# A change to a kernel

A Trainium2 kernel in raw Bass. Each change is traced through the code before it is run; then its result is given, and at the end why.

## The inputs

From the reference program:

~~~python
kernel_name = 'mk_macaron_d2_jaxref_r8_5f0de3'
~~~

The reference program's inputs, by name, type and shape:

~~~text
L0_attn_tokens: float32 [4, 512, 128]
L0_attn_norm_w: float32 [128]
L0_attn_Wq: float32 [128, 1024]
L0_attn_Wkv: float32 [128, 2048]
L0_attn_Wout: float32 [1024, 128]
L0_attn_Wg: float32 [128, 16]
L0_ffn_W1: float32 [512, 128]
L0_ffn_b1: float32 [512]
L0_ffn_W2: float32 [128, 512]
L0_ffn_b2: float32 [128]
L1_attn_ln_gamma: float32 [128]
L1_attn_ln_beta: float32 [128]
L1_attn_w_qkv: float32 [3072, 128]
L1_attn_w_out: float32 [128, 1024]
L1_attn_b_out: float32 [128]
L1_ffn_Wg: float32 [128, 8]
L1_ffn_bg: float32 [8]
L1_ffn_W1: float32 [8, 128, 512]
L1_ffn_W2: float32 [8, 512, 128]
L1_ffn_W3: float32 [8, 128, 512]
~~~

## The kernel

This version passes the check below. Parts that the changes do not touch are left out, as marked.

~~~python
import math
from contextlib import ExitStack
import concourse.bass as bass
from concourse import mybir
from concourse.bass import ds
F32 = mybir.dt.float32
F16 = mybir.dt.float16
BF16 = mybir.dt.bfloat16
I32 = mybir.dt.int32
U32 = mybir.dt.uint32
ALU = mybir.AluOpType
ACT = mybir.ActivationFunctionType
AX = mybir.AxisListType
PHASES = ("ffn", "attn0", "ffn", "moe", "attn1", "moe")
def macaron_block(nc: bass.Bass, ins, out, phases):
    tokens = ins["L0_attn_tokens"]
    NB, SEQ, D = tokens.shape
    P = 128
    TOK = NB * SEQ
    NT = TOK // P
    TPB = SEQ // P
    CH = 512
    NCH = TOK // CH
    TPC = CH // P
    INNER = ins["L0_attn_Wq"].shape[1]
    HEADS = ins["L0_attn_Wg"].shape[1]
    DH = INNER // HEADS
    PAIRS = HEADS // 2
    ITEMS = NB * PAIRS
    DFF = ins["L0_ffn_W1"].shape[0]
    FB = DFF // P
    EXPERTS, _, H = ins["L1_ffn_W1"].shape
    HB = H // P
    TOPK = 2
    PARTS = 2
    HNT = NT // PARTS
    HCH = NCH // PARTS
    HT = (TOPK * TOK // PARTS + EXPERTS * (P - 1)) // P
    ETILES = PARTS * HT
    W_UP = 64.0
    LN_EPS = 1e-5
    RMS_EPS = 2.0 ** -23
    Q_UP = W_UP * DH ** -0.5
    EXP_LIFT = 4.0
    NEG = -1e30
    assert (P, CH, 2 * DH, TPC, TPB, HB) == (128, 512, 128, 4, 4, 4) and D == P
    ctx = ExitStack()
    with ctx:
        def sb(name, shape, dt):
            return ctx.enter_context(nc.sbuf_tensor(name, shape, dt))
        def sem(name):
            return ctx.enter_context(nc.semaphore(name))
        X = sb("X", [P, NT, D], F32)
        XN = sb("XN", [P, NT, D], F32)
        XTh = sb("XTh", [P, TOK], F16)
        XTl = sb("XTl", [P, TOK], F16)
        T32 = sb("T32", [P, CH], F32)
        ident = sb("ident", [P, P], F32)
        identh = sb("identh", [P, P], F16)
        mask_qk = sb("mask_qk", [P, CH], F32)
        tri = sb("tri", [P, 3, P], F16)
        lift = sb("lift", [P, 1], F32)
        ones32 = sb("ones32", [P, P], F32)
        onesh = sb("onesh", [P, P], F16)
        sel = sb("sel", [P, P], F16)
        before = sb("before", [P, P], F16)
        neghalf = sb("neghalf", [P, NT], F32)
        bst = sb("bst", [P, NT, 6], F32)
        mv = sb("mv", [P, NT, 2], F32)
        rstd = sb("rstd", [P, NT], F32)
        shift = sb("shift", [P, NT], F32)
        pw = sb("pw", [P, 2, NT], F32)
        b1t = sb("b1t", [P, FB, P], F16)
        unit = sb("unit", [P, P], F16)
        b2h = sb("b2h", [P, D], F32)
        bout = sb("bout", [P, D], F32)
        normw = sb("normw", [P, 1], F32)
        gamma = sb("gamma", [P, 1], F32)
        beta = sb("beta", [P, 1], F32)
        bgate = sb("bgate", [P, EXPERTS], F32)
        F1 = sb("F1", [P, FB, P], F16)
        F2 = sb("F2", [P, FB, D], F16)
        fsm = sb("fsm", [P, 2, 4], F32)
        WQh = sb("WQh", [P, INNER], F16)
        WQl = sb("WQl", [P, INNER], F16)
        WKh = sb("WKh", [P, INNER], F16)
        WKl = sb("WKl", [P, INNER], F16)
        WVh = sb("WVh", [P, INNER], F16)
        WVl = sb("WVl", [P, INNER], F16)
        WOh = sb("WOh", [P, PAIRS, D], F16)
        WOl = sb("WOl", [P, PAIRS, D], F16)
        WGh = sb("WGh", [P, HEADS], F16)
        WGl = sb("WGl", [P, HEADS], F16)
        gates = sb("gates", [P, NT, HEADS], F32)
        E1h = sb("E1h", [P, EXPERTS, H], F16)
        E1l = sb("E1l", [P, EXPERTS, H], F16)
        E3h = sb("E3h", [P, EXPERTS, H], F16)
        E3l = sb("E3l", [P, EXPERTS, H], F16)
        E2h = sb("E2h", [P, EXPERTS, HB, D], F16)
        E2l = sb("E2l", [P, EXPERTS, HB, D], F16)
        RGh = sb("RGh", [P, EXPERTS], F16)
        RGl = sb("RGl", [P, EXPERTS], F16)
        wg_in = sb("wg_in", [P, HEADS + EXPERTS], F32)
        logits = sb("logits", [P, NT, EXPERTS], F32)
        top8 = sb("top8", [P, NT, 8], F32)
        idx8 = sb("idx8", [P, NT, 8], U32)
        iota_e = sb("iota_e", [P, HNT, EXPERTS], F32)
        upto = sb("upto", [P, EXPERTS, EXPERTS], F32)
        row_no = sb("row_no", [P, P], F16)
        tile_no = sb("tile_no", [P, HT], F16)
        token_1 = sb("token_1", [P, HNT], F16)
        pad_row = sb("pad_row", [P, ETILES], F32)
        stage = sb("stage", [P, 2, 4 * H], F32)
        ARENA = 22320
        GRING = 3
        XRING = 4
        YRING = 4
        arena = sb("arena", [P, ARENA], F32)
        used = [0]
        def carve(shape, dt):
            size = math.prod(shape)
            words = size if dt in (F32, I32, U32) else size // 2
            at = used[0]
            used[0] += words
            assert used[0] <= ARENA, used[0]
            v = arena[:, at:at + words]
            if dt != F32:
                v = v.bitcast(dt)
            names = "abcdef"[:len(shape)]
            if len(shape) > 1:
                v = v.rearrange(f"p ({' '.join(names)}) -> p {' '.join(names)}",
                                **{c: s for c, s in zip(names, shape)})
            return v
        used[0] = 9248
        HH_0 = carve([2, FB, CH], F16)
        HL_0 = carve([2, FB, CH], F16)
        f_in = carve([2, FB, P], F32)
        f_low = carve([2, FB, P], F32)
        used[0] = 0
        HH_1 = carve([FB, CH], F16)
        HL_1 = carve([FB, CH], F16)
        RING = 4
        QKh = carve([RING, 2, CH], F16)
        QKl = carve([RING, 2, CH], F16)
        VH = carve([RING, TPB, 2, DH + 2], F16)
        VL = carve([RING, TPB, 2, DH], F16)
        PCOLS = 1280
        P32 = carve([2, PCOLS], F32)
        PH = carve([2, 2, PCOLS], F16)
        PL = carve([2, 2, PCOLS], F16)
        NM = carve([2, CH], F16)
        MX = carve([TPB, 2, DH], F16)
        O32 = carve([TPB, 2, DH], F32)
        tri_2 = QKl[:, RING - 1, 0, 0:3 * P].rearrange("p (a b) -> p a b", a=3)
        OTh = carve([CH], F16)
        OTl = carve([CH], F16)
        osc = carve([2, 2, TPB], F32)
        masked = carve([2, CH], BF16)
        MX_DONE = (0, 2, 6, 8)
        TRI_AT = (0, DH - 2, 2 * (DH - 2))
        TRI_W = (DH - 2, DH - 2, P - 2 * (DH - 2))
        BIG = 60000.0
        used[0] = 18224
        Yt = carve([NCH, TOPK, TPC, D], F32)
        used[0] = 18224
        in_row = carve([TOPK * HNT, P], F16)
        in_tile = carve([TOPK * HNT, 4, HT], F16)
        sorted_ps = carve([2, HT], F32)
        row_f = carve([4, HT], F32)
        wrow = carve([HT], F32)
        at_i = carve([2, TOPK, HNT], I32)
        at_h = carve([2, TOPK, HNT], F16)
        wh_r = carve([2, TOPK, HNT], F16)
        tile_h = carve([TOPK, HNT], F16)
        idxf = carve([TOPK, HNT], F32)
        hot = carve([TOPK, HNT, EXPERTS], F32)
        hoth = carve([HNT, EXPERTS], F16)
        prod = carve([TOPK, HNT, EXPERTS], F32)
        first = carve([TOPK, HNT], F32)
        wts = carve([4, HNT], F32)
        posf = carve([TOPK, HNT], F32)
        posi = carve([TOPK, HNT], I32)
        cnt_i = carve([2, EXPERTS], I32)
        cnt = carve([4, EXPERTS], F32)
        cum = carve([EXPERTS, EXPERTS], F32)
        tile_e8 = carve([HT, EXPERTS], F32)
        tile_e = carve([2, 64], F32)
        assert used[0] <= ARENA - 1024
        used[0] = ARENA - 1024
        YS = carve([YRING, D], F32)
        tile_ei = carve([64], I32)
        row_i = carve([2, ETILES], I32)
        wup = carve([ETILES], F32)
        used[0] = 2048
        XG = carve([XRING, D], F32)
        XTt = carve([2, 2, P], F16)
        SA = carve([2, H], F32)
        G32 = carve([2, H], F32)
        GH = carve([GRING, HB, P], F16)
        used[0] = 8256
        GL = carve([GRING, HB, P], F16)
        ps = ctx.enter_context(nc.psum_tensor("ps", [P, 8, CH], F32))
        x_rows = [nc.dram_tensor("x_rows0", (HCH * CH, D), F32).ap(),
                  nc.dram_tensor("x_rows1", (HCH * CH, D), F32).ap()]
        y_rows = nc.dram_tensor("y_rows", (TOPK * TOK + ETILES * P, D), F32).ap()
        s_x_in = [sem("x_in0"), sem("x_in1"), sem("x_in2"), sem("x_in3")]
        s_small_in = sem("small_in")
        s_b1_in = sem("b1_in")
        s_b1_set = sem("b1_set")
        s_f_in = sem("f_in")
        s_wa_in = [sem("wa_in0"), sem("wa_in1"), sem("wa_in2"), sem("wa_in3"), sem("wa_in4")]
        s_e_in = [sem("e_in0"), sem("e_in1")]
        s_w1_in = sem("w1_in")
        s_out_done = sem("out_done")
        s_const_pool = sem("const_pool")
        s_dve_step = sem("dve_step")
        s_pool_step = sem("pool_step")
        s_f_abs = sem("f_abs")
        s_f_sum = sem("f_sum")
        s_f_tern = sem("f_tern")
        s_f_tp = sem("f_tp")
        s_f_got = sem("f_got")
        s_wa_hi = sem("wa_hi")
        s_wa_lo = sem("wa_lo")
        s_e_up = sem("e_up")
        s_lo_pool = sem("lo_pool")
        s_w_tp = sem("w_tp")
        s_w_hi = sem("w_hi")
        s_w_lo = sem("w_lo")
        s_ln_mv = sem("ln_mv")
        s_ln_rstd = sem("ln_rstd")
        s_ln_xn = sem("ln_xn")
        s_ln_tp = sem("ln_tp")
        s_ln_hi = sem("ln_hi")
        s_ln_lo = sem("ln_lo")
        s_up_ps = sem("up_ps")
        s_h_hi = sem("h_hi")
        s_h_lo = sem("h_lo")
        s_dn_ps = sem("dn_ps")
        s_x_based = sem("x_based")
        s_x_ffn = sem("x_ffn")
        s_x_att = sem("x_att")
        s_x_half = sem("x_half")
        s_x_moe = sem("x_moe")
        s_g_ps = sem("g_ps")
        s_g_exp = sem("g_exp")
        s_g_one = sem("g_one")
        s_q_ps = sem("q_ps")
        s_k_ps = sem("k_ps")
        s_q_hi = sem("q_hi")
        s_k_hi = sem("k_hi")
        s_q_lo = sem("q_lo")
        s_k_lo = sem("k_lo")
        s_v_ps = sem("v_ps")
        s_v_hi = sem("v_hi")
        s_v_lo = sem("v_lo")
        s_att_set = sem("att_set")
        s_tri_set = sem("tri_set")
        s_mx_set = sem("mx_set")
        s_mx_ps = sem("mx_ps")
        s_mx_red = sem("mx_red")
        s_nm_ps = sem("nm_ps")
        s_nm_sb = sem("nm_sb")
        s_st_ps = sem("st_ps")
        s_ex_p = sem("ex_p")
        s_ph_act = sem("ph_act")
        s_ph_pool = sem("ph_pool")
        s_ph_last = sem("ph_last")
        s_pl_last = sem("pl_last")
        s_pl = sem("pl")
        s_av_ps = sem("av_ps")
        s_o_f = sem("o_f")
        s_o_ev = sem("o_ev")
        s_ot_ps = sem("ot_ps")
        s_oth_sb = sem("oth_sb")
        s_otl_sb = sem("otl_sb")
        s_op_ps = sem("op_ps")
        s_r_ps = sem("r_ps")
        s_r_lg = sem("r_lg")
        s_r_exp = sem("r_exp")
        s_r_hot = sem("r_hot")
        s_r_rank = sem("r_rank")
        s_r_tile = sem("r_tile")
        s_r_row = sem("r_row")
        s_r_sum = sem("r_sum")
        s_r_index = sem("r_index")
        s_r_home = sem("r_home")
        s_r_wset = sem("r_wset")
        s_r_wsum = sem("r_wsum")
        s_r_weight = sem("r_weight")
        s_x_rows = [sem("x_rows0"), sem("x_rows1")]
        s_xg_in = [sem("xg_in0"), sem("xg_in1"), sem("xg_in2"), sem("xg_in3")]
        s_t_ps = sem("t_ps")
        s_t_hi = sem("t_hi")
        s_t_lo = sem("t_lo")
        s_a_ps = sem("a_ps")
        s_b_ps = sem("b_ps")
        s_a_sb = sem("a_sb")
        s_g32_rdy = sem("g32_rdy")
        s_gt_ps = sem("gt_ps")
        s_g_hi = sem("g_hi")
        s_g_lo = sem("g_lo")
        s_y_ps = sem("y_ps")
        s_y_sb = sem("y_sb")
        s_y_out = [sem("y_out0"), sem("y_out1"), sem("y_out2"), sem("y_out3")]
        s_y_got = [sem("y_got0"), sem("y_got1"), sem("y_got2"), sem("y_got3")]
        def moved(m, slot, t):
            return 16 * (m * ((ETILES + XRING - 1 - slot) // XRING) + (t + XRING - 1 - slot) // XRING)
        def stepper(eng, chain):
            n = [0]
            def step(ins):
                n[0] += 1
                ins.then_inc(chain, 1)
                eng.wait_ge(chain, n[0])
            return step
        assert phases == PHASES
        wq0 = ins["L0_attn_Wq"]
        wkv0 = ins["L0_attn_Wkv"]
        wout0 = ins["L0_attn_Wout"].rearrange("(c p) n -> p c n", p=P)
        wqkv1 = ins["L1_attn_w_qkv"].rearrange("(c p) d -> p c d", p=P)
        wout1 = ins["L1_attn_w_out"]
        def staged(i):
            return stage[:, i // 2, (i % 2) * INNER:(i % 2 + 1) * INNER]
        heads = [(wq0, staged(0), WQh[:], WQl[:], Q_UP),
                 (wkv0[:, 0:INNER], staged(1), WKh[:], WKl[:], W_UP),
                 (wkv0[:, INNER:], staged(2), WVh[:], WVl[:], W_UP),
                 (wout0, staged(3).rearrange("p (c n) -> p c n", c=PAIRS), WOh[:], WOl[:], W_UP)]
        experts = []
        for w, h, l in (("L1_ffn_W1", E1h, E1l), ("L1_ffn_W3", E3h, E3l)):
            for e in range(0, EXPERTS, 4):
                experts.append((ins[w][e:e + 4].rearrange("e p h -> p e h"), h[:, e:e + 4, :], l[:, e:e + 4, :]))
        for e in range(0, EXPERTS, 4):
            experts.append((ins["L1_ffn_W2"][e:e + 4].rearrange("e (c p) d -> p e c d", p=P),
                            E2h[:, e:e + 4].rearrange("p e c d -> p e (c d)"),
                            E2l[:, e:e + 4].rearrange("p e c d -> p e (c d)")))
        def quarter(q):
            i, e = q // 4, q % 4
            return stage[:, i % 2, e * H:(e + 1) * H], experts[i][1][:, e], experts[i][2][:, e]
        NORM_ORDER = ((0, 0), (0, 1), (0, 2), (0, 3), (1, 0), (1, 1), (1, 2), (1, 3), (2, 0), (3, 0), (2, 1), (3, 1),
                      (2, 2), (2, 3), (3, 2), (3, 3), (4, 0), (4, 1), (4, 2), (4, 3), (5, 0), (5, 1), (5, 2), (5, 3))
        NORM_NO = {nc_: i + 1 for i, nc_ in enumerate(NORM_ORDER)}
        TP_BANK = {(0, 0): 2, (0, 1): 3, (0, 2): 2, (0, 3): 3, (1, 0): 2, (2, 3): 7, (3, 2): 7, (3, 3): 7, (4, 0): 7,
                   (5, 3): 7}
        NORM_IN_ATTENTION = (1, 4)
        RANK_BANK, SUM_BANK, WEIGHT_BANK = (0, 6), (3, 7), (2, 6)
        STATS = ({3: (1, 1), 6: (1, 2), 8: (1, 3), 11: (2, 0), 18: (3, 0), 19: (2, 1), 26: (3, 1), 27: (2, 2)},
                 {3: (4, 1), 6: (4, 2), 8: (4, 3), 11: (5, 0), 19: (5, 1), 27: (5, 2)})
        FILL = ({1: ("down", 0, 3), 2: ("gate", 0, 0), 5: ("turn", 1, 1), 6: ("gate", 0, 1), 8: ("turn", 1, 2), 9: ("gate", 0, 2),
                 10: ("turn", 1, 3), 11: ("gate", 0, 3), 13: ("turn", 2, 0), 18: ("down", 1, 0), 20: ("turn", 3, 0),
                 21: ("turn", 2, 1), 26: ("down", 1, 1), 27: ("route", 0, 0), 28: ("turn", 3, 1), 29: ("route", 0, 1),
                 30: ("turn", 2, 2)},
                {5: ("turn", 4, 1), 8: ("turn", 4, 2), 10: ("turn", 4, 3), 13: ("turn", 5, 0), 14: ("route", 1, 0),
                 21: ("turn", 5, 1), 22: ("route", 1, 1), 29: ("turn", 5, 2), 30: ("route", 1, 2)})
        for c in range(3):
            for k in range(FB):
                FILL[0][14 + 8 * c + k + c // 2] = ("up", c, k)
        def fill(a, t):
            return FILL[a].get(t, (None, None, None))
        def fill_read(a, t):
            kind, n, c = fill(a, t)
            if kind == "turn":
                return s_ln_lo, NORM_NO[n, c]
            if kind == "up":
                return s_h_lo, NCH * FB + FB * n + c + 1
            if kind == "down":
                return s_x_ffn, NCH * n + c + 1
            if kind == "gate":
                return s_g_exp, c + 1
            return s_r_lg, NCH * n + c + 1
        def tp_bank(n, c):
            return TP_BANK.get((n, c), 1)
        def up_bank(f, c, k):
            if f == 0:
                return (6, 7, 3, 5)[k] if c == NCH - 1 else (6, 7, 0, 1)[k]
            return 6 + k % 2 if c == NCH - 1 else 1
        def dn_bank(f, c):
            return (4, 5, 4, 1)[c] if f == 0 else (6 if c >= 2 else 1)
        def gate_bank(c):
            return 1
        def route_bank(m, c):
            return 6 if c == NCH - 1 or (m, c) == (0, 2) else 1
        def quarters(t):
            return (t - 2,) if 2 <= t < 26 else ()
        def late_k(a, t):
            p, m, s, v, o = items(t)
            return p is not None and s is not None and not fill(a, t)[0]
        def hidden(f, c, k):
            u = NCH * FB * f + FB * c + k
            if f == 0:
                return u, HH_0[:, c % 2, k, :], HL_0[:, c % 2, k, :]
            return u, HH_1[:, k, :], HL_1[:, k, :]
        def halves(f, c):
            return (HH_0[:, c % 2], HL_0[:, c % 2]) if f == 0 else (HH_1, HL_1)
        LAGS = (0, 1, 2, 3, 4)
        TURNS = ITEMS + LAGS[-1]
        def items(t):
            return tuple(t - lag if 0 <= t - lag < ITEMS else None for lag in LAGS)
        def seq_of(j):
            return j // PAIRS
        def run_items(body):
            for t in range(TURNS):
                body(t)
        MAX_UNITS = (((3, 0),), ((2, 0), (0, 3 * P)), ((1, 0),))
        EXP_UNITS = (((0, 0),), ((1, 0), (3, 3 * P)), ((2, 0),))
        UNIT_AT = (0, CH, 2 * CH)
        UNIT_W = (CH, CH, 2 * P)
        KEY_AT = {k: UNIT_AT[u] + at for u, unit in enumerate(EXP_UNITS) for k, at in unit}
        TLAGS = (0, 1, 2, 3)
        OUT_LAG = 8
        def run_tiles(m, stages, carried):
            for t in range(ETILES + TLAGS[-1]):
                for f, lag in zip(stages, TLAGS):
                    if f is not None and 0 <= t - lag < ETILES:
                        f(t - lag, ETILES * m + t - lag)
                carried(m, t)
        def second_weights(i):
            bank = ps[:, 6 + i % 2, :]
            if i < 6:
                h_, l_, up = ((WQh, WQl, Q_UP), (WKh, WKl, W_UP), (WVh, WVl, W_UP))[i // 2]
                c = CH * (i % 2)
                return h_[:, c:c + CH], l_[:, c:c + CH], bank, up
            c = 4 * (i - 6)
            return WOh[:, c:c + 4], WOl[:, c:c + 4], bank.rearrange("p (c n) -> p c n", c=4), W_UP
        block = ctx.enter_context(nc.Block())
        @block.sync
        def _(sp):
            small = ((normw[:], ins["L0_attn_norm_w"].rearrange("(p a) -> p a", a=1)),
                     (gamma[:], ins["L1_attn_ln_gamma"].rearrange("(p a) -> p a", a=1)),
                     (beta[:], ins["L1_attn_ln_beta"].rearrange("(p a) -> p a", a=1)),
                     (b2h[:], ins["L0_ffn_b2"].partition_broadcast(P)),
                     (bout[:], ins["L1_attn_b_out"].partition_broadcast(P)),
                     (bgate[:], ins["L1_ffn_bg"].partition_broadcast(P)))
            sp.dma_start(f_in[:, 0], ins["L0_ffn_W1"].rearrange("(c p) d -> p c d", p=P)).then_inc(s_f_in, 16)
            sp.dma_start(f_in[:, 1], ins["L0_ffn_W2"].rearrange("p (c f) -> p c f", c=FB)).then_inc(s_f_in, 16)
            x_in = tokens.rearrange("b (t p) d -> p (b t) d", p=P)
            for c in range(1, NCH):
                sp.dma_start(X[:, TPC * c:TPC * (c + 1), :], x_in[:, TPC * c:TPC * (c + 1), :]).then_inc(s_x_in[c], 16)
            for dst, src in small:
                sp.dma_start(dst, src, allow_slow_non_contiguous=True).then_inc(s_small_in, 16)
            for i, (src, dst, _, _, _) in enumerate(heads):
                sp.dma_start(dst, src).then_inc(s_wa_in[i], 16)
            sp.dma_start(wg_in[:, 0:HEADS], ins["L0_attn_Wg"]).then_inc(s_wa_in[4], 16)
            sp.dma_start(wg_in[:, HEADS:HEADS + EXPERTS], ins["L1_ffn_Wg"]).then_inc(s_wa_in[4], 16)
            for i, (src, hi, lo) in enumerate(experts):
                if i == 0:
                    sp.wait_ge(s_wa_lo, 2)
                elif i == 1:
                    sp.wait_ge(s_lo_pool, 2)
                else:
                    sp.wait_ge(s_lo_pool, 2 + 4 * (i - 1))
                if len(src.shape) == 4:
                    dst = stage[:, i % 2, :].rearrange("p (e c d) -> p e c d", e=4, c=HB)
                else:
                    dst = stage[:, i % 2, :].rearrange("p (e h) -> p e h", e=4)
                sp.dma_start(dst, src).then_inc(s_e_in[i % 2], 16)
            sp.wait_ge(s_lo_pool, 2 + 4 * len(experts))
            flat = stage[:].rearrange("p a b -> p (a b)")
            sp.dma_start(flat[:, 0:3 * INNER].rearrange("p (c d) -> p c d", d=D), wqkv1).then_inc(s_w1_in, 16)
            sp.dma_start(flat[:, 3 * INNER:4 * INNER], wout1).then_inc(s_w1_in, 16)
            def moe(n, m):
                for c in range(NCH):
                    sp.wait_ge(s_ln_xn, NORM_NO[n, c])
                    at = c % HCH * CH
                    sp.dma_start(x_rows[c // HCH][at:at + CH].rearrange("(p t) d -> p t d", t=TPC),
                                 XN[:, TPC * c:TPC * (c + 1), :]).then_inc(s_x_rows[c // HCH], 16)
                for h in range(PARTS):
                    for k in range(YRING):
                        sp.wait_ge(s_y_out[k], moved(m, k, HT * (h + 1)))
                    for c in range(HCH * h, HCH * (h + 1)):
                        for j in range(TOPK):
                            at = j * TOK + c * CH
                            sp.dma_start(Yt[:, c, j],
                                         y_rows[at:at + CH].rearrange("(p t) d -> p t d", t=TPC)
                                         ).then_inc(s_y_got[c], 16)
                    if m == 1:
                        stored(h)
            x_out = out.rearrange("b (t p) d -> p (b t) d", p=P)
            def stored(h):
                for c in range(HCH * h, HCH * (h + 1)):
                    sp.wait_ge(s_x_moe, TOPK * (NCH + c + 1))
                    sp.dma_start(x_out[:, TPC * c:TPC * (c + 1), :], X[:, TPC * c:TPC * (c + 1), :]
                                 ).then_inc(s_out_done, 16)
            moe(3, 0)
            moe(5, 1)
            sp.wait_ge(s_out_done, 16 * NCH)
        @block.gpsimd
        def _(pool):
            g = nc.gpsimd
            step = stepper(pool, s_pool_step)
            step(g.memset(ones32[:], 1.0))
            step(g.affine_select(out=ident[:], in_=ones32[:], pattern=[[-1, P]], compare_op=ALU.is_equal, fill=0.0,
                                 base=0, channel_multiplier=1))
            g.memset(neghalf[:], -0.5)
            g.tensor_copy(identh[:], ident[:]).then_inc(s_const_pool, 1)
            g.memset(unit[:], 0.0)
            step(g.memset(b1t[:], 0.0))
            step(g.memset(unit[0:1], 1.0 / W_UP))
            g.memset(unit[32:33], 1.0 / W_UP).then_inc(s_b1_set, 1)
            pool.wait_ge(s_b1_set, 1)
            def rstd_of(n, c):
                pool.wait_ge(s_ln_mv, NORM_NO[n, c])
                t4 = slice(TPC * c, TPC * (c + 1))
                mean, var = mv[:, t4, 0], mv[:, t4, 1]
                twice = {1: RMS_EPS, 4: LN_EPS}.get(n)
                g.tensor_scalar(pw[:, 1, t4], mean, -1.0, None, ALU.mult)
                if twice is None:
                    step(g.tensor_scalar(pw[:, 0, t4], var, LN_EPS, None, ALU.add))
                else:
                    step(g.tensor_scalar(pw[:, 0, t4], var, 1.0 + twice, LN_EPS * twice, ALU.mult, ALU.add))
                step(g.tensor_tensor(rstd[:, t4], pw[:, 0, t4], neghalf[:, t4], ALU.pow))
                g.tensor_tensor(shift[:, t4], pw[:, 1, t4], rstd[:, t4], ALU.mult).then_inc(s_ln_rstd, 1)
            def base_add(n, c, row):
                pool.wait_ge(s_ln_xn, NORM_NO[n, c])
                xs = X[:, TPC * c:TPC * (c + 1), :]
                g.tensor_tensor(xs, xs, row.unsqueeze(1).broadcast_to([P, TPC, D]), ALU.add).then_inc(s_x_based, 1)
            def head_low(i):
                _, src, hi, lo, _ = heads[i]
                pool.wait_ge(s_e_up, i - 1)
                g.tensor_tensor(lo, src, hi, ALU.subtract).then_inc(s_lo_pool, 1)
            def quarter_low(q):
                src, hi, lo = quarter(q)
                pool.wait_ge(s_e_up, 2 + q + 1)
                g.tensor_tensor(lo, src, hi, ALU.subtract).then_inc(s_lo_pool, 1)
            def x_moe(c):
                pool.wait_ge(s_y_got[c], 16 * TOPK)
                pool.wait_ge(s_x_half, c + 1)
                for j in range(TOPK):
                    pool.wait_ge(s_x_moe, TOPK * c + j)
                    xs = X[:, TPC * c:TPC * (c + 1), :]
                    g.tensor_tensor(xs, xs, Yt[:, c, j], ALU.add).then_inc(s_x_moe, 1)
            def attention_set():
                g.memset(MX, 0.0)
                g.memset(VH, 1.0).then_inc(s_att_set, 1)
            def attention_masks():
                step(g.memset(sel[:], 0.0))
                step(g.memset(sel[0:1], 1.0))
                step(g.memset(sel[DH:DH + 1], 1.0))
                g.memset(lift[:], EXP_LIFT)
                step(g.memset(mask_qk[:], 0.0))
                step(g.affine_select(out=mask_qk[:, CH - P:CH], in_=mask_qk[:, CH - P:CH], pattern=[[-1, P]],
                                     compare_op=ALU.is_ge, fill=NEG, base=0, channel_multiplier=1))
# ... lines 542 to 554 left out
            def step_rows(a):
                rows = MX[:, :, :, 1:DH - 1]
                pool.wait_ge(s_att_set, a + 1)
                for n_, c in enumerate(TRI_AT):
                    if 3 * a + n_ > 0:
                        pool.wait_ge(s_mx_set, 3 * a + n_)
                    g.affine_select(out=rows, in_=rows, pattern=[[0, TPB], [0, 2], [1, DH - 2]],
                                    compare_op=ALU.not_equal, fill=BIG, base=c, channel_multiplier=-1
                                    ).then_inc(s_mx_set, 1)
# ... lines 564 to 646 left out
            def moe(m):
                def gather(t):
                    if t % HT == 0:
                        pool.wait_ge(s_r_index, PARTS * m + t // HT + 1)
                        pool.wait_ge(s_x_rows[t // HT], 16 * HCH * (m + 1))
                    if t >= XRING:
                        pool.wait_ge(s_t_ps, ETILES * m + t - XRING + 1)
                    g.indirect_dma_start(XG[:, t % XRING, :], None, x_rows[t // HT],
                                         bass.IndirectOffsetOnAxis(ap=row_i[:, 0, t:t + 1], axis=0)
                                         ).then_inc(s_xg_in[t % XRING], 16)
                def scatter(t):
                    if t % HT == 0:
                        pool.wait_ge(s_r_home, PARTS * m + t // HT + 1)
                    pool.wait_ge(s_y_sb, ETILES * m + t + 1)
                    g.indirect_dma_start(y_rows, bass.IndirectOffsetOnAxis(ap=row_i[:, 1, t:t + 1], axis=0),
                                         YS[:, t % YRING, :], None).then_inc(s_y_out[t % YRING], 16)
                for u in range(ETILES + OUT_LAG):
                    if u < ETILES:
# ... lines 665 to 675 left out
        def _(act):
# ... lines 677 to 680 left out
            def normed(n, c):
                act.wait_ge(s_ln_rstd, NORM_NO[n, c])
                for t in range(TPC * c, TPC * (c + 1)):
                    ins_ = a_.activation(XN[:, t, :], X[:, t, :], ACT.Identity, scale=rstd[:, t:t + 1],
                                         bias=shift[:, t:t + 1])
                ins_.then_inc(s_ln_xn, 1)
            def turned_x(n, c):
                act.wait_ge(s_ln_tp, NORM_NO[n, c])
                o = XTh[:, c * CH:(c + 1) * CH]
                bank = ps[:, tp_bank(n, c), :]
                if n == 1:
                    ins_ = a_.activation(o, bank, ACT.Copy, scale=normw[:])
                elif n == 4:
                    ins_ = a_.activation(o, bank, ACT.Identity, scale=gamma[:], bias=beta[:])
                else:
                    ins_ = a_.activation(o, bank, ACT.Copy)
                ins_.then_inc(s_ln_hi, 1)
            def hidden_high(f, c, k):
                u, hi, _ = hidden(f, c, k)
                act.wait_ge(s_up_ps, u + 1)
                if f == 0 and c >= 2:
                    act.wait_ge(s_dn_ps, c - 1)
                if f == 1 and c >= 1:
                    act.wait_ge(s_dn_ps, NCH + c)
                a_.activation(hi, ps[:, up_bank(f, c, k), :], ACT.Relu).then_inc(s_h_hi, 1)
            def ternary(k):
                act.wait_ge(s_f_tp, k + 1)
                a_.activation((F1, F2)[k][:].rearrange("p a b -> p (a b)"), ps[:, 1 + 3 * k, :], ACT.Copy
                              ).then_inc(s_f_got, 1)
            def gate_exp(c):
                act.wait_ge(s_g_ps, c + 1)
                a_.activation(gates[:, TPC * c:TPC * (c + 1), :].rearrange("p a b -> p (a b)"),
                              ps[:, gate_bank(c), 0:TPC * HEADS], ACT.Exp, scale=-1.0 / W_UP).then_inc(s_g_exp, 1)
            def head_high(i):
                _, src, hi, _, up = heads[i]
                act.wait_ge(s_wa_in[i], 16)
                ins_ = a_.activation(hi, src, ACT.Copy, scale=up)
                if i < 2:
                    ins_.then_inc(s_wa_hi, 1)
                else:
                    a_.activation(src, src, ACT.Copy, scale=up).then_inc(s_e_up, 1)
            def quarter_high(q):
                src, hi, _ = quarter(q)
                act.wait_ge(s_e_in[q // 4 % 2], 16 * (q // 8 + 1))
                a_.activation(hi, src, ACT.Copy, scale=W_UP)
                a_.activation(src, src, ACT.Copy, scale=W_UP).then_inc(s_e_up, 1)
# ... lines 727 to 759 left out
            def chosen_exp(m, h):
                w = PARTS * m + h
                act.wait_ge(s_r_exp, 2 * w + 1)
                a_.activation(wts[:, 1, :], wts[:, 0, :], ACT.Exp).then_inc(s_r_exp, 1)
# ... lines 764 to 768 left out
                    def exps(u):
                        j = base + s
                        act.wait_ge(s_st_ps, 3 * j + u + 1)
                        if s >= 1:
                            act.wait_ge(s_pl, 3 * (j - 1) - a + u + 1)
                        a_.activation(P32[:, :, UNIT_AT[u]:UNIT_AT[u] + UNIT_W[u]], ps[:, 4:6, 0:UNIT_W[u]], ACT.Exp,
                                      bias=lift[:]).then_inc(s_ex_p, 1)
                    def p_high():
                        j = base + s
                        act.wait_ge(s_ex_p, 3 * j + 1)
                        if s >= 2:
                            act.wait_ge(s_av_ps, j - 1)
                        a_.activation(PH[:, s & 1, :, 0:CH], P32[:, :, 0:CH], ACT.Copy).then_inc(s_ph_act, 1)
                    def p_high_last(u):
                        j = base + s
                        cols = slice(UNIT_AT[u], UNIT_AT[u] + UNIT_W[u])
                        act.wait_ge(s_ex_p, 3 * j + u + 1)
                        a_.activation(PH[:, s & 1, :, cols], P32[:, :, cols], ACT.Copy).then_inc(s_ph_last, 1)
                    def q_high():
                        j = base + p
                        act.wait_ge(s_q_ps, j + 1)
                        if p >= RING:
                            act.wait_ge(s_st_ps, 3 * (j - RING) + 3)
                        a_.activation(QKh[:, p % RING, 0], ps[:, 0, :], ACT.Copy, scale=1.0 / W_UP).then_inc(s_q_hi, 1)
                    def k_high():
                        j = base + p
                        act.wait_ge(s_k_ps, j + 1)
                        a_.activation(QKh[:, p % RING, 1], ps[:, 1, :], ACT.Copy, scale=1.0 / W_UP).then_inc(s_k_hi, 1)
                    def turned_high():
                        j = base + o
                        act.wait_ge(s_ot_ps, j + 1)
                        if o >= 1:
                            act.wait_ge(s_op_ps, j)
                        a_.activation(OTh, ps[:, 7, :], ACT.Copy).then_inc(s_oth_sb, 1)
                    def v_high():
                        j = base + p
                        act.wait_ge(s_v_ps, j + 1)
                        if p >= RING:
                            act.wait_ge(s_av_ps, j - RING + 1)
                        a_.activation(VH[:, p % RING, :, :, 0:DH],
                                      ps[:, 0, :].rearrange("p (a b c) -> p a b c", a=TPB, b=2), ACT.Copy,
                                      scale=1.0 / W_UP).then_inc(s_v_hi, 1)
                    def minus_max():
                        j = base + m
                        act.wait_ge(s_nm_ps, j + 1)
                        if m >= 2:
                            act.wait_ge(s_st_ps, 3 * (j - 2) + 3)
                        a_.activation(NM[:, m & 1], ps[:, 2, :], ACT.Copy, scale=-1.0).then_inc(s_nm_sb, 1)
# ... lines 817 to 892 left out
            def second_high(i):
                act.wait_ge(s_w_tp, i + 1)
                hi, lo, src, up = second_weights(i)
                a_.activation(hi, src, ACT.Copy, scale=up).then_inc(s_w_hi, 1)
            def moe(m):
                a_.activation(fsm[:, 1, 0:1], fsm[:, 0, 0:1], ACT.Silu)
                def token_high(t, w):
                    act.wait_ge(s_t_ps, w + 1)
                    if t >= 2:
                        act.wait_ge(s_b_ps, w - 1)
                    a_.activation(XTt[:, t % 2, 0], ps[:, 0, 0:P], ACT.Copy).then_inc(s_t_hi, 1)
                def gate(t, w):
                    if t % HT == 0:
                        act.wait_ge(s_r_weight, PARTS * m + t // HT + 1)
                    act.wait_ge(s_a_ps, w + 1)
                    if t >= 2:
                        act.wait_ge(s_g32_rdy, w - 1)
                    a_.activation(SA[:, t % 2, :], ps[:, 1, :], ACT.Silu, scale=wup[:, t:t + 1]).then_inc(s_a_sb, 1)
                def product_high(t, w):
                    act.wait_ge(s_gt_ps, w + 1)
                    if t >= GRING:
                        act.wait_ge(s_y_ps, w - GRING + 1)
                    a_.activation(GH[:, t % GRING].rearrange("p a b -> p (a b)"), ps[:, 3 + t % 2, :], ACT.Copy
                                  ).then_inc(s_g_hi, 1)
                def result(t, w):
                    k = t % YRING
                    act.wait_ge(s_y_ps, w + 1)
                    if t >= YRING:
                        act.wait_ge(s_y_out[k], moved(m, k, t))
                    a_.activation(YS[:, k, :], ps[:, 5, 0:D], ACT.Copy, scale=0.5 / W_UP).then_inc(s_y_sb, 1)
                run_tiles(m, (token_high, gate, product_high, result), carried)
            attention(0)
# ... lines 925 to 960 left out
            def hidden_low(f, c, k):
                u, hi, lo = hidden(f, c, k)
                dve.wait_ge(s_h_hi, u + 1)
                v_.scalar_tensor_tensor(lo, ps[:, up_bank(f, c, k), :], 0.0, hi, ALU.max, ALU.subtract
                                        ).then_inc(s_h_lo, 1)
            def x_ffn(f, c):
                dve.wait_ge(s_dn_ps, NCH * f + c + 1)
                dve.wait_ge(s_x_based, NCH * f + c + 1)
                xs = X[:, TPC * c:TPC * (c + 1), :]
                v_.scalar_tensor_tensor(xs, ps[:, dn_bank(f, c), :].rearrange("p (t d) -> p t d", t=TPC), 0.5, xs,
                                        ALU.mult, ALU.add).then_inc(s_x_ffn, 1)
            def head_low(i):
                _, src, hi, lo, up = heads[i]
                dve.wait_ge(s_wa_hi, i + 1)
                v_.scalar_tensor_tensor(lo, src, up, hi, ALU.mult, ALU.subtract).then_inc(s_wa_lo, 1)
            def gate_one(c):
                dve.wait_ge(s_g_exp, c + 1)
                gs = gates[:, TPC * c:TPC * (c + 1), :]
                v_.tensor_scalar(gs, gs, 1.0, None, ALU.add).then_inc(s_g_one, 1)
# ... lines 980 to 993 left out
            def ternary(k):
                step(v_.tensor_scalar(f_low[:, k], f_in[:, k], fsm[:, k, 3:4], None, ALU.is_lt))
                v_.scalar_tensor_tensor(f_in[:, k], f_in[:, k], fsm[:, k, 2:3], f_low[:, k], ALU.is_gt, ALU.subtract
                                        ).then_inc(s_f_tern, 1)
# ... lines 998 to 1030 left out
            def gate_low():
                dve.wait_ge(s_wa_hi, 4)
                v_.scalar_tensor_tensor(WGl[:], wg_in[:, 0:HEADS], W_UP, WGh[:], ALU.mult, ALU.subtract).then_inc(s_wa_lo, 1)
                v_.scalar_tensor_tensor(RGl[:], wg_in[:, HEADS:HEADS + EXPERTS], W_UP, RGh[:], ALU.mult, ALU.subtract
                                        ).then_inc(s_wa_lo, 1)
            def x_moe(m, c):
                xs = X[:, TPC * c:TPC * (c + 1), :]
                dve.wait_ge(s_y_got[c], 16 * TOPK * (m + 1))
                for j in range(TOPK):
                    if j == 0:
                        dve.wait_ge(s_x_half, NCH * m + c + 1)
                    else:
                        dve.wait_ge(s_x_moe, TOPK * (NCH * m + c) + j)
                    v_.tensor_tensor(xs, xs, Yt[:, c, j], ALU.add).then_inc(s_x_moe, 1)
# ... lines 1045 to 1065 left out
                    def q_low():
                        j, r = base + p, p % RING
                        dve.wait_ge(s_q_hi, j + 1)
                        v_.scalar_tensor_tensor(QKl[:, r, 0], ps[:, 0, :], 1.0 / W_UP, QKh[:, r, 0], ALU.mult,
                                                ALU.subtract).then_inc(s_q_lo, 1)
                    def k_low():
                        j, r = base + p, p % RING
                        dve.wait_ge(s_k_hi, j + 1)
                        v_.scalar_tensor_tensor(QKl[:, r, 1], ps[:, 1, :], 1.0 / W_UP, QKh[:, r, 1], ALU.mult,
                                                ALU.subtract).then_inc(s_k_lo, 1)
                    def p_low_last():
                        cols = slice(UNIT_AT[2], UNIT_AT[2] + UNIT_W[2])
                        dve.wait_ge(s_ph_last, 2 * (a + 1))
                        v_.tensor_tensor(PL[:, s & 1, :, cols], P32[:, :, cols], PH[:, s & 1, :, cols], ALU.subtract
                                         ).then_inc(s_pl_last, 1)
                    def turned_low():
                        dve.wait_ge(s_oth_sb, base + o + 1)
                        v_.tensor_tensor(OTl, ps[:, 7, :], OTh, ALU.subtract).then_inc(s_otl_sb, 1)
                    def v_low():
                        r = p % RING
                        dve.wait_ge(s_v_hi, base + p + 1)
                        v_.scalar_tensor_tensor(VL[:, r].rearrange("p a b c -> p (a b) c"),
                                                ps[:, 0, :].rearrange("p (a c) -> p a c", a=2 * TPB), 1.0 / W_UP,
                                                VH[:, r].rearrange("p a b c -> p (a b) c")[:, :, 0:DH],
                                                ALU.mult, ALU.subtract
                                                ).then_inc(s_v_lo, 1)
# ... lines 1092 to 1111 left out
                    def add_out():
                        dve.wait_ge(s_op_ps, base + o + 1)
                        if o >= 1:
                            dve.wait_ge(s_x_att, base + o)
                        if a == 1 and o % PAIRS == 0:
                            dve.wait_ge(s_x_based, 2 * NCH + seq_of(o) + 1)
                        q = seq_of(o) * TPB
                        xs = X[:, q:q + TPB, :]
                        v_.scalar_tensor_tensor(xs, ps[:, 1, :].rearrange("p (t d) -> p t d", t=TPB), 1.0 / W_UP, xs,
                                                ALU.mult, ALU.add).then_inc(s_x_att, 1)
# ... lines 1122 to 1208 left out
            def sorted_half(m, h, j):
                blk = slice(j * HNT, (j + 1) * HNT)
                half = [P, HNT, HT]
                v_.tensor_tensor(in_row[:, blk, :], row_no[:].unsqueeze(1).broadcast_to([P, HNT, P]),
                                 at_h[:, 1, j].unsqueeze(2).broadcast_to([P, HNT, P]), ALU.is_equal)
                step(v_.tensor_tensor(in_tile[:, blk, 1, :], tile_no[:].unsqueeze(1).broadcast_to(half),
                                      at_h[:, 0, j].unsqueeze(2).broadcast_to(half), ALU.is_equal))
                v_.tensor_tensor(in_tile[:, blk, 0, :], in_tile[:, blk, 1, :],
                                 token_1[:].unsqueeze(2).broadcast_to(half), ALU.mult).then_inc(s_r_row, 1)
            def index_half(m, h):
                w = PARTS * m + h
                at = slice(HT * h, HT * (h + 1))
                bank = SUM_BANK[h]
                dve.wait_ge(s_r_sum, w + 1)
                step(v_.tensor_scalar(row_f[:, 0, :], ps[:, bank, 0:HT], -1.0, 0.0, ALU.add, ALU.max))
                v_.tensor_copy(row_i[:, 0, at], row_f[:, 0, :]).then_inc(s_r_index, 1)
            def tiles_half(m, h):
                at = slice(HT * h, HT * (h + 1))
                step(v_.tensor_tensor(tile_e8, tile_no[:].unsqueeze(2).broadcast_to([P, HT, EXPERTS]),
                                      cnt[:, 2, :].unsqueeze(1).broadcast_to([P, HT, EXPERTS]), ALU.is_ge))
                step(v_.tensor_reduce(tile_e[:, 0, 0:HT], tile_e8, AX.X, ALU.add))
                step(v_.tensor_scalar(tile_e[:, 1, 0:HT], tile_e[:, 0, 0:HT], float(EXPERTS - 1), float(H),
                                      ALU.min, ALU.mult))
                v_.tensor_copy(tile_ei[:, at], tile_e[:, 1, 0:HT]).then_inc(s_r_tile, 1)
# ... lines 1233 to 1278 left out
            def second_low(i):
                dve.wait_ge(s_w_hi, i + 1)
                hi, lo, src, up = second_weights(i)
                v_.scalar_tensor_tensor(lo, src, up, hi, ALU.mult, ALU.subtract).then_inc(s_w_lo, 1)
            def x_halved(n, m, c):
                xs = X[:, TPC * c:TPC * (c + 1), :]
                dve.wait_ge(s_ln_xn, NORM_NO[n, c])
                v_.scalar_tensor_tensor(xs, XN[:, TPC * c:TPC * (c + 1), :], 0.5, xs, ALU.mult, ALU.add
                                        ).then_inc(s_x_half, 1)
# ... lines 1288 to 1328 left out
                def token_low(t, w):
                    dve.wait_ge(s_t_hi, w + 1)
                    v_.tensor_tensor(XTt[:, t % 2, 1], ps[:, 0, 0:P], XTt[:, t % 2, 0], ALU.subtract
                                     ).then_inc(s_t_lo, 1)
                def product(t, w):
                    if t % HT == 0:
                        dve.wait_ge(s_r_weight, PARTS * m + t // HT + 1)
                    dve.wait_ge(s_a_sb, w + 1)
                    dve.wait_ge(s_b_ps, w + 1)
                    if t >= 2:
                        dve.wait_ge(s_gt_ps, w - 1)
                    v_.scalar_tensor_tensor(G32[:, t % 2, :], ps[:, 2, :], wup[:, t:t + 1], SA[:, t % 2, :], ALU.mult,
                                            ALU.mult).then_inc(s_g32_rdy, 1)
                def product_low(t, w):
                    g = t % GRING
                    dve.wait_ge(s_g_hi, w + 1)
                    v_.tensor_tensor(GL[:, g].rearrange("p a b -> p (a b)"), ps[:, 3 + t % 2, :],
                                     GH[:, g].rearrange("p a b -> p (a b)"), ALU.subtract).then_inc(s_g_lo, 1)
# ... lines 1347 to 1354 left out
        def _(pe):
            mm = nc.tensor.matmul
            def turned_x(n, c):
                pe.wait_ge(s_ln_xn, NORM_NO[n, c])
                for i in range(TPC):
                    ins_ = nc.tensor.transpose(ps[:, tp_bank(n, c), i * P:(i + 1) * P], XN[:, TPC * c + i, :], ident[:])
                ins_.then_inc(s_ln_tp, 1)
            def split_mm(dst, sh, sl, mh, ml, inc=None):
                mm(dst, sh, mh, start=True, stop=False)
                mm(dst, sh, ml, start=False, stop=False)
                ins_ = mm(dst, sl, mh, start=False, stop=True)
                if inc is not None:
                    ins_.then_inc(inc, 1)
                return ins_
# ... lines 1369 to 1392 left out
            def gate(c):
                pe.wait_ge(s_ln_lo, NORM_NO[1, c])
                if c == 0:
                    pe.wait_ge(s_wa_lo, 4)
                for i in range(TPC):
                    tok = slice((TPC * c + i) * P, (TPC * c + i + 1) * P)
                    split_mm(ps[:, gate_bank(c), i * HEADS:(i + 1) * HEADS], XTh[:, tok], XTl[:, tok], WGh[:], WGl[:],
                             s_g_ps if i == TPC - 1 else None)
            def route(m, c):
                pe.wait_ge(s_ln_lo, NORM_NO[3 + 2 * m, c])
                for t in range(TPC * c, TPC * (c + 1)):
                    tok = slice(t * P, (t + 1) * P)
                    split_mm(ps[:, route_bank(m, c), t * EXPERTS:(t + 1) * EXPERTS], XTh[:, tok], XTl[:, tok], RGh[:],
                             RGl[:], s_r_ps if t == TPC * c + TPC - 1 else None)
# ... lines 1407 to 1411 left out
            def ternary(k):
                pe.wait_ge(s_f_tern, k + 1)
                for c in range(FB):
                    ins_ = nc.tensor.transpose(ps[:, 1 + 3 * k, c * P:(c + 1) * P], f_in[:, k, c, :], ident[:])
                ins_.then_inc(s_f_tp, 1)
# ... lines 1417 to 1454 left out
                    def project_k():
                        if p > LAGS[-1]:
                            pe.wait_ge(s_x_att, base + p - LAGS[-1])
                        elif fill(a, t - 1)[0]:
                            pe.wait_ge(*fill_read(a, t - 1))
                        hp = slice((p % PAIRS) * P, (p % PAIRS + 1) * P)
                        seq = slice(seq_of(p) * SEQ, (seq_of(p) + 1) * SEQ)
                        split_mm(ps[:, 1, :], WKh[:, hp], WKl[:, hp], XTh[:, seq], XTl[:, seq], s_k_ps)
                    def project_v():
                        pe.wait_ge(s_q_lo, base + p + 1)
                        if p == 0 and a == 0:
                            pe.wait_ge(s_lo_pool, 1)
                        hp = slice((p % PAIRS) * P, (p % PAIRS + 1) * P)
                        for i in range(TPB):
                            k = seq_of(p) * SEQ + i * P
                            tok = slice(k, k + P)
                            split_mm(ps[:, 0, i * P:(i + 1) * P], XTh[:, tok], XTl[:, tok], WVh[:, hp], WVl[:, hp],
                                     s_v_ps if i == TPB - 1 else None)
# ... lines 1473 to 1508 left out
                    def max_rows():
                        pe.wait_ge(s_mx_red, 8 * (base + m) + 8)
                        if m == 0:
                            pe.wait_ge(s_mx_set, 3 * (a + 1))
                        for i in range(TPB):
                            ins_ = mm(ps[:, 2, i * P:(i + 1) * P], MX[:, i].rearrange("p x d -> p (x d)"), identh[:],
                                      start=True, stop=True)
                        ins_.then_inc(s_nm_ps, 1)
# ... lines 1517 to 1570 left out
                    def turn_outputs():
                        pe.wait_ge(s_o_ev, base + o + 1)
                        for i in range(TPB):
                            ins_ = nc.tensor.transpose(ps[:, 7, i * P:(i + 1) * P],
                                                       O32[:, i].rearrange("p x d -> p (x d)"), ident[:])
                        ins_.then_inc(s_ot_ps, 1)
# ... lines 1577 to 1640 left out
            def sums_half(m, h):
                w = PARTS * m + h
                for j in (1, 0):
                    pe.wait_ge(s_r_row, TOPK * w + 2 - j)
                    sets = 1 + j
                    for t in range(HNT):
                        ins_ = mm(ps[:, SUM_BANK[h], 0:sets * HT], in_row[:, j * HNT + t, :],
                                  in_tile[:, j * HNT + t, 0:sets, :].rearrange("p a b -> p (a b)"),
                                  start=(j == 1 and t == 0), stop=(j == 0 and t == HNT - 1))
                ins_.then_inc(s_r_sum, 1)
            def weights_half(m, h):
                w = PARTS * m + h
                pe.wait_ge(s_r_wset, 2 * (w + 1))
                for b in range(TOPK * HNT):
                    ins_ = mm(ps[:, WEIGHT_BANK[h], 0:2 * HT], in_row[:, b, :],
                              in_tile[:, b, 2:4, :].rearrange("p a b -> p (a b)"),
                              start=(b == 0), stop=(b == TOPK * HNT - 1))
                ins_.then_inc(s_r_wsum, 1)
            def routed(m, t):
                if t == 1:
                    ranks_half(m, 1)
                if t == 4:
                    sums_half(m, 1)
                if t == 6:
                    weights_half(m, 1)
            def second_turned(i):
                if i >= 2:
                    pe.wait_ge(s_w_lo, i - 1)
                for b in range(4):
                    c = 4 * i + b
                    ins_ = nc.tensor.transpose(ps[:, 6 + i % 2, b * P:(b + 1) * P],
                                               stage[:].rearrange("p a b -> p (a b)")[:, c * P:(c + 1) * P], ident[:])
                ins_.then_inc(s_w_tp, 1)
# ... lines 1674 to 1710 left out
            def moe(m):
                pe.wait_ge(s_r_tile, PARTS * m + 1)
                offsets = []
                def load_offsets(t):
                    _, at = nc.values_load_multi_w_load_instructions(
                        tile_ei[0:1, t:min(t + 8, HT * (t // HT + 1))], engines=(mybir.EngineType.PE,), min_val=0,
                        max_val=(EXPERTS - 1) * H,
                        skip_runtime_bounds_check_because="VectorE clamps the expert to the last one before it scales")
                    offsets.extend(at)
                load_offsets(0)
                def turned_token(t, w):
                    pe.wait_ge(s_xg_in[t % XRING], moved(m, t % XRING, t + 1))
                    if t >= 1:
                        pe.wait_ge(s_t_lo, w)
                    nc.tensor.transpose(ps[:, 0, 0:P], XG[:, t % XRING, :], ident[:]).then_inc(s_t_ps, 1)
                def up(t, w):
                    k, e = t % 2, offsets[t]
# ... lines 1728 to 1741 left out
                def turned_product(t, w):
                    k = t % 2
                    pe.wait_ge(s_g32_rdy, w + 1)
                    if t >= 2:
                        pe.wait_ge(s_g_lo, w - 1)
                    for f in range(HB):
                        ins_ = nc.tensor.transpose(ps[:, 3 + k, f * P:(f + 1) * P], G32[:, k, f * P:(f + 1) * P], ident[:])
                    ins_.then_inc(s_gt_ps, 1)
# ... lines 1750 to 1767 left out
def kernel(**inputs):
# ... lines 1769 to 1774 left out
    for name, a in inputs.items():
        a = _np.ascontiguousarray(a)
        arrays[f"in_{name}"] = a
        args[name] = nc.dram_tensor(f"in_{name}", a.shape, _mybir.dt.from_np(a.dtype), kind="ExternalInput").ap()
    shape = inputs["L0_attn_tokens"].shape
    out = nc.dram_tensor("out_x", shape, _mybir.dt.float32, kind="ExternalOutput").ap()
# ... lines 1781 to 1783 left out
~~~

## The check

Each version is built for the chip and then run in the instruction-level simulator with its race detector on. The run must end, and the outputs must be finite and agree with the reference within bounds. A version can fail by a data race, a semaphore race, a deadlock, NaN or inf, wrong values, a read of memory that it has not written, or a refusal by the build. The simulator fills memory that was never written with NaN and refuses most reads of bytes that still belong to an earlier tile.

## Change 1, to the kernel above

~~~diff
--- before.py
+++ after.py
@@ -113,8 +113,8 @@
         stage = sb("stage", [P, 2, 4 * H], F32)
         ARENA = 22320
         GRING = 3
-        XRING = 4
-        YRING = 4
+        XRING = 8
+        YRING = 8
         arena = sb("arena", [P, ARENA], F32)
         used = [0]
         def carve(shape, dt):
@@ -185,9 +185,8 @@
         cum = carve([EXPERTS, EXPERTS], F32)
         tile_e8 = carve([HT, EXPERTS], F32)
         tile_e = carve([2, 64], F32)
-        assert used[0] <= ARENA - 1024
-        used[0] = ARENA - 1024
-        YS = carve([YRING, D], F32)
+        assert used[0] <= ARENA - 512
+        used[0] = ARENA - 512
         tile_ei = carve([64], I32)
         row_i = carve([2, ETILES], I32)
         wup = carve([ETILES], F32)
@@ -199,6 +198,7 @@
         GH = carve([GRING, HB, P], F16)
         used[0] = 8256
         GL = carve([GRING, HB, P], F16)
+        YS = carve([YRING, D], F32)
         ps = ctx.enter_context(nc.psum_tensor("ps", [P, 8, CH], F32))
         x_rows = [nc.dram_tensor("x_rows0", (HCH * CH, D), F32).ap(),
                   nc.dram_tensor("x_rows1", (HCH * CH, D), F32).ap()]
@@ -289,7 +289,8 @@
         s_r_wsum = sem("r_wsum")
         s_r_weight = sem("r_weight")
         s_x_rows = [sem("x_rows0"), sem("x_rows1")]
-        s_xg_in = [sem("xg_in0"), sem("xg_in1"), sem("xg_in2"), sem("xg_in3")]
+        s_xg_in = [sem("xg_in0"), sem("xg_in1"), sem("xg_in2"), sem("xg_in3"), sem("xg_in4"), sem("xg_in5"),
+                   sem("xg_in6"), sem("xg_in7")]
         s_t_ps = sem("t_ps")
         s_t_hi = sem("t_hi")
         s_t_lo = sem("t_lo")
@@ -302,7 +303,8 @@
         s_g_lo = sem("g_lo")
         s_y_ps = sem("y_ps")
         s_y_sb = sem("y_sb")
-        s_y_out = [sem("y_out0"), sem("y_out1"), sem("y_out2"), sem("y_out3")]
+        s_y_out = [sem("y_out0"), sem("y_out1"), sem("y_out2"), sem("y_out3"), sem("y_out4"), sem("y_out5"),
+                   sem("y_out6"), sem("y_out7")]
         s_y_got = [sem("y_got0"), sem("y_got1"), sem("y_got2"), sem("y_got3")]
         def moved(m, slot, t):
             return 16 * (m * ((ETILES + XRING - 1 - slot) // XRING) + (t + XRING - 1 - slot) // XRING)
~~~

### Trace

1. The diff, hunk by hunk.
- Hunk 1: `XRING` and `YRING` go from 4 to 8. This touches `XG`, `YS`, `moved`, and the slot indices in `gather`, `scatter`, `turned_token`, `result` and the SP `moe`.
- Hunk 2: the tail region starts at `ARENA - 512` instead of `ARENA - 1024`. `YS` leaves it; `tile_ei`, `row_i`, `wup` stay.
- Hunk 3: `YS` is carved directly after `GL`.
- Hunks 4 and 5: `s_xg_in` and `s_y_out` get eight semaphores each.

2. Sizes. `TP_BANK` and `NORM_ORDER` use four chunks, so NCH = 4, TOK = 2048, NT = 16, HNT = 8, HCH = 2. `top8` and the groups of four experts point to EXPERTS = 8, and H = 512. Then HT = (2048 + 8·127)//128 = 23 and ETILES = 46. FB = 4, from the four-entry `up_bank` tuple.

3. Tail region. The old tail began at 21296 with `YS` of 512 words, so `tile_ei` began at 21808. The new start is 22320 − 512 = 21808. `tile_ei` (64), `row_i` (92) and `wup` (46) keep their addresses and end at 22010, inside 22320. The first assert is only loosened.

4. Does the larger `XG` push the carve from 2048 into `GL` at 8256? In words:
- `XG` 8·128 = 1024: 2048–3072
- `XTt` 256: 3072–3328
- `SA` 1024: 3328–4352
- `G32` 1024: 4352–5376
- `GH` 3·512/2 = 768: 5376–6144

The old end was 5632. The new end, 6144, is below 8256.

5. What lies under the 512 new words 5632–6144? The attention carve from 0 is: `HH_1` 0–1024, `HL_1` 1024–2048, `QKh` 4·2·512/2 = 2048 words at 2048–4096, `QKl` 4096–6144, `VH` 4·4·2·66/2 = 1056 at 6144–7200, `VL` 1024 at 7200–8224, `P32` 2560 at 8224–10784, `PH` 10784–13344.

`QKl` slot 3 is therefore 5632–6144. `tri_2 = QKl[:, RING - 1, 0, 0:3 * P]` covers 192 words, 5632–5824. The old MoE carve ended exactly at 5632, so it left `tri_2` alone. The new `GH` slots are slot 0 at 5376–5632, slot 1 at 5632–5888 and slot 2 at 5888–6144. `GH` slot 1 now covers all of `tri_2`.

6. Is `tri_2` live while a MoE phase runs? The name suggests a second `tri` table, in the ring slot that attention fills last (`p % RING` = 3, at turn 3). The phase order is ffn, attn0, ffn, moe, attn1, moe. `q_low` of attention 0 writes `QKl[:, 3, 0]` for p = 3, 7, …, so anything in `tri_2` must be used before `q_low` for p = 3 of the attention that follows.

A separate `tri` tensor exists outside the arena. `step_rows(a)` rewrites the `MX` rows for each attention using `TRI_AT`, and a semaphore `s_tri_set` exists. The only window in which slot 3 of `QKl` is free and a table is of use is before turn 3 of an attention. For a = 0 that window precedes every MoE. For a = 1 it adjoins MoE 0.

The writer and the reader of `tri_2` are left out (lines 542–554, 564–646, attention, scores).

7. Who writes `GH` slot 1, and what orders it?
`a_.activation(GH[:, t % GRING]..., ps[:, 3 + t % 2, :], ACT.Copy).then_inc(s_g_hi, 1)` writes it for t = 1, 4, …, 43. Its waits are `s_gt_ps >= w + 1` and `s_y_ps >= w - GRING + 1`. Neither names `s_tri_set`.

If `tri_2` is used only at the start of attention 0, then `GH` slot 1 merely follows attention 0's `QKl` use, as old `GH` did in slot 2 (4864–5632), and nothing new arises. If it is set up for attention 1 during or before MoE 0, `product_high` overwrites it or races with it. The printed lines show the overlap but not the timing. The old layout ending precisely at 5632 and restarting `GL` at 8256 suggests that the gap was kept on purpose. `GL` (768 words) would also not have fitted below 6144, and the words from 6144 hold `VH`, which `attention_set` memsets.

8. New place of `YS`. `GL` covers 8256–9024, so `YS` covers 9024–10048. That lies within `P32` (8224–10784) and over `HH_0` (from 9248). `HH_0` belongs to the first FFN, which ends before attention 0.

- ScalarE writes `P32` in `exps` and writes `YS` in `result`.
- The reader of `YS` is a DMA, `scatter`.

Forward, after attention: `result` waits on `s_y_ps`, downstream of routing on the final `X`, so the last `P32` readers have finished.

9. Backward, from MoE 0 into attention 1. The last scatters (t = 38…45) read `YS` slots and increment `s_y_out[t % 8]`. `exps` for a = 1, s = 0 then writes `P32[:, :, 0:512]`, which is words 8224–8736 and 9504–10016, over `YS` slots 3–7. Its only wait at s = 0 is `act.wait_ge(s_st_ps, 3 * j + u + 1)`.

The chain is: scores ← q and k projections of sequence 0 ← norm (4, 0) ← `x_moe` chunk 0 ← `s_y_got[0]` ← SP at h = 0, which waits `sp.wait_ge(s_y_out[k], moved(m, k, HT * (h + 1)))`. That covers only tiles 0–22. The wait for all 46 scatters comes at h = 1 and gates chunks 2 and 3, whose norms feed later items. `STATS` places (5, 0…2) and (4, 1…3) during attention 1, so attention 1 begins with chunk 0 alone.

No printed wait on ScalarE covers the scatters of tiles 38–45 before `exps`. ScalarE has only issued `result(45)`. The Trainium skill, "DMA: Bandwidth & Descriptors", states that only the full semaphore count shows a DMA has finished. Formerly `YS` sat at 21296–21808, above the attention carve, and no such order was needed. The start of attention on ScalarE is left out and could hold a wait, but a wait on `s_y_out` had no purpose in the old layout. `GL` in `P32` is read by TensorE, whose queue comes before the scores.

10. Ring counts. `moved` uses `XRING` for both rings, and they are equal.
- `turned_token` t = 0: (1+7)//8 = 1, so 16. For t = 8: (9+7)//8 = 2, so 32. For t = 45, slot 5: (46+2)//8 = 6.
- Per-MoE totals: 6 for slots 0–5 and 5 for slots 6–7, summing to 46.
- `result` t = 8, k = 0 waits for 16, the scatter of tile 0.
- SP at h = 0, k = 7: 23//8 = 2 (tiles 7, 15). At k = 6: 24//8 = 3 (tiles 6, 14, 22). Both are correct, though a later scatter may pass these values before SP observes them, as could happen before the change.

11. Deadlock. `gather(t)` waits for `turned_token(t − 8)` and `result(t)` waits for `scatter(t − 8)`. Both are looser than before, so `OUT_LAG` = 8 closes no new cycle. Eight more semaphores give about 115, below the 256 on the core, of which some are reserved.

12. Weighing. The counts, space and semaphores hold. Two new overlaps remain. The firmer one is the tail scatters of MoE 0 reading `YS` while attention 1's first `exps` writes `P32`, with no printed wait between them. The `GH`/`tri_2` overlap is a further possible conflict. The forecast is a data race.

Verdict before the run: it fails with a data race (chance of passing: 27 in 100).

### Result

The version failed with a data race.

~~~text
RaceCondition: Single-core race (core 0)
WRITE(arena) without proper synchronization with prior op READ(arena) that updates y_out3 to 96, but this WRITE only waited on y_out3 >= 80. The prior op is SDMA packets on SWDGE queue 0 (qPoolDynamic) engines 0,1,2,3,4,5,6,7,8,9,10,11,12,13,14,15 (#89 on engine 0).
Prior Instruction I-1094 :  PL DMACopy out=[dt.float32@y_rows_set:[[128, 9984], [1, 128]]] in=[dt.float32@arena_set+9408:[[22320, 128], [1, 128]], dt.int32@arena_set+21961:[[22320, 128], [1, 1]], R[Pool_last_index_1092]] queue=qPoolDynamic mode=Copy oob_is_err=True cce_op=AluOpType.bypass single_packet=False ant_dge_precooked=False  update:S[y_out3]+=16
Current Instruction I-3581 : ACT Activation wait:S[st_ps]>=97 out=[dt.float32@arena_set+8224:[[22320, 128], [1280, 2], [1, 512]]] in=[dt.float32@ps_set+2048:[[4096, 128], [1, 1024]], dt.float32@lift_set:[[1, 128], [1, 1]], 1, 0] func=ActivationFunctionType.Exp  update:S[ex_p]++1
~~~

## Trying a fix

Step 9 found it: I-1094 is MoE 0's tile-43 scatter, reading `YS` slot 3 at 9408 and raising `y_out3` to 96; I-3581 is attention 1's first `exps` over `P32`, ordered only after 80. `YS` belongs above attention's carve. Step 6's possible `GH`/`tri_2` overlap is removed too.

~~~diff
--- before.py
+++ after.py
@@ -186,6 +186,7 @@
         tile_e8 = carve([HT, EXPERTS], F32)
         tile_e = carve([2, 64], F32)
-        assert used[0] <= ARENA - 512
-        used[0] = ARENA - 512
+        assert used[0] <= ARENA - 1280
+        used[0] = ARENA - 1280
+        YS = carve([YRING, D], F32)
         tile_ei = carve([64], I32)
         row_i = carve([2, ETILES], I32)
@@ -196,8 +197,7 @@
         SA = carve([2, H], F32)
         G32 = carve([2, H], F32)
+        used[0] = 8256
         GH = carve([GRING, HB, P], F16)
-        used[0] = 8256
         GL = carve([GRING, HB, P], F16)
-        YS = carve([YRING, D], F32)
         ps = ctx.enter_context(nc.psum_tensor("ps", [P, 8, CH], F32))
         x_rows = [nc.dram_tensor("x_rows0", (HCH * CH, D), F32).ap(),
~~~

Routing scratch ends at 21025; `YS` takes 21040–22064 and the index tables end at 22266, inside 22320. Attention stops at 18224. `Yt` chunks 2 and 3 overlap `YS`, but SP loads them after all 46 scatters. `GH` and `GL` take 8256–9792, read only by TensorE before the next scores. `G32` ends at 5376, clear of `tri_2`. Left-out users of these words are the remaining risk. Chance of passing: 88 in 100.

The patched version passed the check.

The run confirms that raising `YS` clears the reported race; no chip run was made. The patch cures it by space, adding no order; eight-deep rings stay. A full wait on every `s_y_out` before attention 1's first `exps` would order the reported pair too; that version was not run. Moving `GH` off `tri_2` guards against a guess at left-out lines; no run tested it alone. "read only by TensorE" is false: `product_low` on VectorE reads `GH` too.

## Why change 1 failed

The rule, from the Trainium skill, "DMA: Bandwidth & Descriptors": of its semaphore's counts, only the full one shows that a DMA has finished. In the original kernel `YS` lay at 21296–21808, above the attention carve, so no such wait was needed.

A chip is exposed too: a late scatter would send exponentials in place of the last 32 columns of tile 43 (not run).

The trace in hindsight. The forecast was right. Step 9 decided it, naming the reported pair.

False steps:
- Step 7, "slot 2 (4864–5632)": `QKl` slot 2 is 5120–5632; old `GH` also covered half of slot 1.
- Step 8, "ends before attention 0": `FILL[0]` runs `("down", 0, 3)` at turn 1.
- Step 8, "downstream of routing on the final `X`, so the last `P32` readers have finished": the first half's tiles rest on chunks 0 and 1, which `FILL[0]` routes at turns 27 and 29 while `P32` is still in use, so routing alone does not give that order.
- Step 11, "about 115": 119 + 8 = 127.

Steps 6 and 7 guessed at the left-out users of `tri_2`. The patched version removes that `GH` overlap, so its pass does not show whether the overlap did harm. Step 9 left open a wait in ScalarE's left-out lines; the message shows that none covers this scatter.

To carry over. When a ring buffer read by DMAs moves inside a shared arena, find the next phase's writers of those words and check that each is ordered, by its own wait or through others, after the full count of the last DMA on each slot that it overlaps; the ring's reuse waits leave the final round uncovered.
